# A change to a kernel

A Trainium2 kernel in Tile. Each change is traced through the code before it is run; then its result is given, and at the end why.

## The inputs

From the reference program:

~~~python
kernel_name = 'mk_decoder_postln_d2_seqx_r4_c6a919'
~~~

The reference program's inputs, by name, type and shape:

~~~text
x: float32 [32, 100, 256]
ctx_1024: float32 [32, 361, 256]
mask_BxSxS2_ff1: float32 [32, 100, 361]
mask_BxS2_ff1: float32 [32, 361]
L0_attn_w_qkv: float32 [768, 256]
L0_attn_w_conv1: float32 [256]
L0_xattn_W_k: float32 [256, 256]
L0_xattn_b_k: float32 [256]
L0_xattn_W_o: float32 [256, 256]
L0_xattn_b_o: float32 [256]
L0_ffn_Wg: float32 [256, 1]
L0_ffn_Wq: float32 [256, 256]
L0_ffn_Wk: float32 [256, 256]
L0_ffn_Wv: float32 [256, 256]
L0_ffn_Wo: float32 [256, 256]
L1_attn_Wq: float32 [256, 256]
L1_attn_bq: float32 [256]
L1_attn_Wk: float32 [256, 256]
L1_attn_bk: float32 [256]
L1_attn_Wv: float32 [256, 256]
L1_attn_bv: float32 [256]
L1_attn_Wo: float32 [256, 256]
L1_attn_bo: float32 [256]
L1_xattn_Wq: float32 [256, 256]
L1_xattn_bq: float32 [256]
L1_xattn_Wk: float32 [256, 256]
L1_xattn_bk: float32 [256]
L1_xattn_Wv: float32 [256, 256]
L1_xattn_bv: float32 [256]
L1_xattn_Wo: float32 [256, 256]
L1_xattn_bo: float32 [256]
L1_ffn_w_int8: int32 [256, 256]
L1_ffn_weight_scale: float32 []
L1_ffn_bias: float32 [256]
~~~

## The kernel

This version passes the check below. Parts that the changes do not touch are left out, as marked.

~~~python
import math
from contextlib import ExitStack
import concourse.bass as bass
import concourse.tile as tile
from concourse import mybir
from concourse.masks import make_identity
from concourse._compat import with_exitstack
F32 = mybir.dt.float32
I32 = mybir.dt.int32
AF = mybir.ActivationFunctionType
ALU = mybir.AluOpType
AX = mybir.AxisListType
# ... lines 13 to 18 stand in the diff
TOPK = S // 2
SLOT = 64
HALF_BAND = 64
KC = [(0, 128), (128, 128), (256, 105)]
EPS_LN = 1e-5
# ... lines 24 to 29 left out
def decoder_kernel(ctx: ExitStack, tc: tile.TileContext, a: dict, out: bass.AP):
    nc = tc.nc
    const = ctx.enter_context(tc.tile_pool(name="const", bufs=1))
    wp = ctx.enter_context(tc.tile_pool(name="weights", bufs=1))
    small = ctx.enter_context(tc.tile_pool(name="small", bufs=3))
    mm = ctx.enter_context(tc.tile_pool(name="mm", bufs=4, space=bass.MemoryType.PSUM))
    scp = ctx.enter_context(tc.tile_pool(name="scp", bufs=2, space=bass.MemoryType.PSUM))
    def bank(name):
        return mm.tile([P, 512], F32, tag="mm", name=name)
    ident = const.tile([P, P], F32, name="ident")
    make_identity(nc, ident)
    mhalf = const.tile([P, G], F32, name="mhalf")
    nc.gpsimd.memset(mhalf, -0.5)
    ones = const.tile([P, S], F32, name="ones")
    nc.gpsimd.memset(ones, 1.0)
    band = const.tile([S, S], F32, name="band")
    nc.gpsimd.memset(band, 0.0)
    for sign in (1, -1):
        nc.gpsimd.affine_select(
            out=band, in_=band, compare_op=ALU.is_ge, fill=NEG, base=HALF_BAND,
            pattern=[[sign, S]], channel_multiplier=-sign,
# ... lines 51 to 53 left out
    nc.gpsimd.affine_select(
        out=lower, in_=lower, compare_op=ALU.is_gt, fill=0.0, base=0,
        pattern=[[-1, S]], channel_multiplier=1,
    )
    slot_i = const.tile([S, TOPK], I32, name="slot_i")
    nc.gpsimd.iota(slot_i, pattern=[[1, TOPK]], base=0, channel_multiplier=0)
    slots = const.tile([S, SLOT], F32, name="slots")
    nc.gpsimd.memset(slots, -1.0)
    nc.vector.tensor_copy(slots[:, :TOPK], slot_i)
    blk = const.tile([P, 8, DH], F32, name="blk")
    nc.gpsimd.memset(blk, 1.0)
    nc.gpsimd.affine_select(
        out=blk, in_=blk, compare_op=ALU.is_ge, fill=0.0, base=0,
        pattern=[[-DH, 8], [0, DH]], channel_multiplier=1,
    )
    nc.gpsimd.affine_select(
        out=blk, in_=blk, compare_op=ALU.is_ge, fill=0.0, base=DH - 1,
        pattern=[[DH, 8], [0, DH]], channel_multiplier=-1,
    )
    par = const.tile([P, 2], F32, name="par")
    nc.vector.tensor_reduce(
        par, blk[:, :, 0:1].rearrange("p (q j) o -> p j (q o)", j=2), AX.X, ALU.add
    )
    halves = const.tile([2 * TOPK, 2], F32, name="halves")
    nc.gpsimd.memset(halves, 1.0)
    nc.gpsimd.affine_select(
        out=halves[:, 0:1], in_=halves[:, 0:1], compare_op=ALU.is_ge, fill=0.0, base=TOPK - 1,
        pattern=[[0, 1]], channel_multiplier=-1,
    )
    nc.gpsimd.affine_select(
        out=halves[:, 1:2], in_=halves[:, 1:2], compare_op=ALU.is_ge, fill=0.0, base=-TOPK,
        pattern=[[0, 1]], channel_multiplier=1,
    )
# ... lines 87 to 95 stand in the diff
        nc.scalar.dma_start(t, a[name])
        return t
    def load_row(pool, name):
        t = pool.tile([S, D], F32, name="r_" + name)
        nc.scalar.dma_start(t, a[name].partition_broadcast(S))
# ... lines 101 to 131 stand in the diff
            e = pa.tile([B, n], F32, name="e_" + name)
            s = pa.tile([B, 1], F32, name="s_" + name)
            nc.scalar.activation(e, src, AF.Exp, bias=nm, accum_out=s)
            r = pa.tile([B, 1], F32, name="rs_" + name)
# ... lines 136 to 198 stand in the diff
        pav = bank("pav")
# ... lines 200 to 231 stand in the diff
    bo0 = load_row(wp, "L0_xattn_b_o")
    wgf = load_row(wp, "L0_ffn_Wg")
    wqf = load_w(wp, "wqf", a["L0_ffn_Wq"])
    wkf = load_w(wp, "wkf", a["L0_ffn_Wk"])
    wvf = load_w(wp, "wvf", a["L0_ffn_Wv"])
    wof = load_w(wp, "wof", a["L0_ffn_Wo"])
    wqa = load_w(wp, "wqa", a["L1_attn_WqT"])
    wka = load_w(wp, "wka", a["L1_attn_WkT"])
    wva = load_w(wp, "wva", a["L1_attn_WvT"])
    woa = load_w(wp, "woa", a["L1_attn_WoT"])
    bqa = load_col(wp, "L1_attn_bq")
    bka = load_col(wp, "L1_attn_bk")
    bva = load_row(wp, "L1_attn_bv")
    boa = load_row(wp, "L1_attn_bo")
    b_ffn = load_row(wp, "L1_ffn_bias")
    lseq = wp.tile([B, S2], F32, name="lseq")
    with tc.tile_pool(name="pw", bufs=1) as pw:
        sm = pw.tile([B, S2], F32, name="sm")
        nc.sync.dma_start(sm, a["mask_BxS2_ff1"])
        smc = pw.tile([B, S2], F32, name="smc")
        nc.vector.tensor_scalar_max(smc, sm, LN_MIN)
        nc.scalar.activation(smc, smc, AF.Ln)
        nc.vector.tensor_scalar(sm, sm, 0.0, NEG, ALU.is_equal, ALU.mult)
        nc.vector.tensor_add(lseq, sm, smc)
        wqT = load_w(pw, "wqT1", a["L1_xattn_WqT"])
        wkT1 = load_w(pw, "wkT1", a["L1_xattn_WkT"])
        wvT1 = load_w(pw, "wvT1", a["L1_xattn_WvT"])
        wo1 = load_w(pw, "wo1", a["L1_xattn_Wo"])
# ... lines 260 to 263 left out
        def product(lhs, rhs, name):
            t = wp.tile([P, 2, D], F32, name=name)
            pp = bank("p" + name)
# ... lines 267 to 272 left out
        def product_col(lhs, col, name):
            t = wp.tile([P, 2], F32, name=name)
            pp = bank("p" + name)
            for m in range(2):
                for k in range(2):
                    nc.tensor.matmul(pp[:, m : m + 1], lhs[:, k, chunk(m)], col[:, k : k + 1],
                                     start=(k == 0), stop=(k == 1))
            nc.vector.tensor_copy(t, pp[:, 0:2])
            return t
        wqk1 = product(wqT, wkT1, "wqk1")
        wvo1 = product(wvT1, wo1, "wvo1")
        bqk1 = product_col(wkT1, bq1, "bqk1")
        wqb1 = product_col(wqT, bk1, "wqb1")
        def spread_col(col, name):
            t = pw.tile([P, 2, S], F32, name=name)
            for k in range(2):
                nc.vector.tensor_scalar_mul(t[:, k, :], ones, col[:, k : k + 1])
# ... lines 290 to 294 left out
        bqbk = wp.tile([S, 1], F32, name="bqbk")
        nc.vector.tensor_copy(bqbk, pbb[:S, 0:1])
# ... lines 297 to 300 left out
        bvo1 = wp.tile([S, D], F32, name="bvo1")
        nc.vector.tensor_tensor(bvo1, pbo[:S, :D], bo1, ALU.add)
        wi = pw.tile([P, 2, D], I32, name="wi")
        nc.scalar.dma_start(wi, a["L1_ffn_wT"].rearrange("(k p) o -> p k o", p=P))
        ws = pw.tile([P, 1], F32, name="ws")
# ... lines 306 to 338 stand in the diff
        s = state[g]
        pq = bank("pq_" + name)
        for m in range(2):
# ... lines 342 to 348 stand in the diff
            for m in range(2):
                nc.scalar.activation(qk[:, m, :], pq[:, m * GS : (m + 1) * GS], AF.Identity, bias=b_qk[:, m : m + 1])
        prb = bank("prb_" + name)
        for b in range(G):
            for k in range(2):
                nc.tensor.matmul(prb[:S, b : b + 1], xT[:, k, b * S : (b + 1) * S], row_vec[:, k : k + 1],
                                 start=(k == 0), stop=(k == 1))
        rb = small.tile([S, G], F32, tag="rb", name="rb_" + name)
        if row_const is None:
            nc.vector.tensor_copy(rb, prb[:S, 0:G])
        else:
            nc.vector.tensor_scalar_add(rb, prb[:S, 0:G], row_const)
# ... lines 361 to 367 stand in the diff
            sc = ps[:S, :S2]
# ... lines 369 to 375 stand in the diff
                nc.vector.scalar_tensor_tensor(e, sc, rb[:, b : b + 1], logs[:, b, :], ALU.add, ALU.add)
                nc.vector.tensor_reduce(mx[:, b : b + 1], e, AX.X, ALU.max)
            else:
# ... lines 379 to 396 stand in the diff
        for b in range(G):
            for m in range(2):
# ... lines 399 to 407 stand in the diff
        x = s["x"]
        s["ctxT"] = []
        for b in range(G):
            t = cxp.tile([P, 2, S2], F32, tag="ctxT", name=f"ctxT{g}_{b}")
            for k in range(2):
                pt = bank(f"pc{g}_{b}_{k}")
# ... lines 414 to 419 stand in the diff
        nc.vector.tensor_scalar_max(logs, cm, LN_MIN)
# ... lines 421 to 432 stand in the diff
                nc.scalar.activation(dst[:, :, j, :], src, AF.Copy, scale=par[:, j : j + 1])
            else:
                for m in range(2):
                    nc.vector.tensor_scalar(dst[:, m, j, :], src[:, m, :], bias[:, m : m + 1], par[:, j : j + 1],
                                            ALU.add, ALU.mult)
    def layer0_routed(g):
        s = state[g]
        x = s["x"]
        lg = small.tile([S, G], F32, tag="lg", name=f"lg{g}")
        rank = small.tile([S, G, 2], F32, tag="rank", name=f"rank{g}")
        junk = wk.tile([S, D], F32, tag="junk", bufs=1, name=f"junk{g}")
        wide = wk.tile([S, G, S], F32, tag="wide", bufs=1, name=f"wide{g}")
        pl = bank(f"plg{g}")
        for b in range(G):
            nc.vector.scalar_tensor_tensor(junk, x[:, b, :], 1.0, wgf, ALU.mult, ALU.mult, accum_out=lg[:, b : b + 1])
            nc.gpsimd.tensor_scalar_mul(wide[:, b, :], ones[:S, :], lg[:, b : b + 1])
            nc.tensor.transpose(pl[:S, b * S : (b + 1) * S], wide[:, b, :], ident[:S, :S])
        for b in range(G):
            row = pl[:S, b * S : (b + 1) * S]
            nc.vector.tensor_scalar(junk[:, :S], row, lg[:, b : b + 1], None, ALU.is_gt, ALU.add,
                                    accum_out=rank[:, b, 0:1])
            nc.vector.scalar_tensor_tensor(junk[:, S : 2 * S], row, lg[:, b : b + 1], lower, ALU.is_equal, ALU.mult,
                                           accum_out=rank[:, b, 1:2])
        rk = small.tile([S, G], F32, tag="rk", name=f"rk{g}")
        nc.vector.tensor_reduce(rk, rank, AX.X, ALU.add)
        gate = small.tile([S, G], F32, tag="gate", name=f"gate{g}")
# ... lines 459 to 464 stand in the diff
        psel = bank(f"psel{g}")
# ... lines 466 to 500 stand in the diff
                pv[: 2 * TOPK, b * D : (b + 1) * D].rearrange("p (q j e) -> p q j e", q=8, j=2),
# ... lines 502 to 508 stand in the diff
                r = slice(32 * (2 * h + ii), 32 * (2 * h + ii) + 32)
                for m in range(2):
                    for b in range(G):
                        nc.tensor.matmul(
                            sc[b * SLOT : (b + 1) * SLOT, ii, m * 2 * TOPK : (m + 1) * 2 * TOPK],
                            q[r, m, b * SLOT : (b + 1) * SLOT],
                            kk[r, m, :, b * SLOT : b * SLOT + TOPK], start=True, stop=True,
                        )
            sv = sc[:, :, : 4 * TOPK].rearrange("p i (q n) -> p i q n", n=TOPK)
            mx = small.tile([P, 8], F32, tag="fmx", name=f"fmx{g}_{h}")
            nc.vector.tensor_reduce(mx.rearrange("p (i q) -> p i q", i=2), sv, AX.X, ALU.max)
            e = wk.tile([P, 8, TOPK], F32, tag="fe", name=f"fe{g}_{h}")
            nc.vector.tensor_tensor(
                e.rearrange("p (i q) n -> p i q n", i=2), sv,
# ... lines 523 to 556 stand in the diff
                nc.tensor.matmul(pf[:S, b * D : (b + 1) * D], oT[:, b, m * S : (m + 1) * S], wof[:, m, :],
                                 start=(m == 0), stop=(m == 1))
# ... lines 559 to 569 stand in the diff
            for m in range(2):
# ... lines 571 to 596 stand in the diff
                    r = slice(32 * (2 * h + ii), 32 * (2 * h + ii) + 32)
                    for m in range(2):
                        nc.tensor.matmul(sc[:S, ii, m * GS : (m + 1) * GS], q[r, m, b * S : (b + 1) * S],
                                         kk[r, m, :, b * S : (b + 1) * S], start=True, stop=True)
                e = wk.tile([S, 8, S], F32, tag="ae", name=f"ae{g}_{b}_{h}")
                nc.vector.tensor_tensor(
                    e.rearrange("p (i q) n -> p i q n", i=2),
                    sc[:S, :, : 4 * S].rearrange("p i (q n) -> p i q n", n=S),
                    band.unsqueeze(1).unsqueeze(1).to_broadcast([S, 2, 4, S]), ALU.add,
                )
                mx = small.tile([S, 8], F32, tag="amx", name=f"amx{g}_{b}_{h}")
# ... lines 608 to 650 stand in the diff
            nc.scalar.activation(xn[:, b, :], x[:, b, :], AF.Square, accum_out=ss[:, b : b + 1])
        nc.vector.tensor_scalar(ss, ss, 1.0 / D, EPS_RMS, ALU.mult, ALU.add)
        rs = small.tile([S, G], F32, tag="rms", name=f"rms{g}")
# ... lines 654 to 659 stand in the diff
        qs = small.tile([S, G], F32, tag="qs", name=f"qs{g}")
        nc.vector.reciprocal(qs, am)
        nc.vector.tensor_scalar_mul(qs, qs, 127.0)
        qi = small.tile([S, G], F32, tag="qi", name=f"qi{g}")
        nc.vector.reciprocal(qi, qs)
        for b in range(G):
            nc.vector.tensor_scalar(xn[:, b, :], xn[:, b, :], qs[:, b : b + 1], ROUND, ALU.mult, ALU.add)
# ... lines 667 to 692 stand in the diff
    import concourse.bacc as _bacc
    import concourse.tile as _tile
    from concourse import mybir as _mybir
    from concourse.bass_utils import run_bass_kernel_spmd as _run
    i = {k: _np.asarray(v) for k, v in inputs.items()}
    given = {n: i[n] for n in (
        "x", "ctx_1024", "mask_BxSxS2_ff1", "mask_BxS2_ff1", "L0_attn_w_qkv", "L0_xattn_W_k",
# ... lines 700 to 724 left out
~~~

## The check

Each version is built for the chip and then run in the instruction-level simulator with its race detector on. The run must end, and the outputs must be finite and agree with the reference within bounds. A version can fail by a data race, a semaphore race, a deadlock, NaN or inf, wrong values, a read of memory that it has not written, or a refusal by the build. The simulator fills memory that was never written with NaN and refuses most reads of bytes that still belong to an earlier tile. Tile gives a tile its slot at its first write; tiles of one tag take their slots in the order in which the code first writes them, while other ready work may be reordered; a deadlock over slots is found when the kernel is built.

## Change 1, to the kernel above

~~~diff
--- before.py
+++ after.py
@@ -13,6 +13,7 @@
 B, S, S2, D = 32, 100, 361, 256
 P = 128
 H, DH = 16, 16
+E1 = DH + 1
 G = 2
 NG = B // G
 GS = G * S
@@ -87,9 +88,24 @@
     x_all = const.tile([S, B, D], F32, name="x_all")
     for i in range(0, B, 8):
         nc.sync.dma_start(x_all[:, i : i + 8, :], a["x"][i : i + 8].rearrange("b n d -> n b d"))
-    def load_w(pool, name, src, eng=None):
+    cxp = ctx.enter_context(tc.tile_pool(name="cxp", bufs=4 * G))
+    state: dict = {}
+    def load_group(g):
+        s = state[g] = {"ctx": [], "x": x_all[:, g * G : (g + 1) * G, :]}
+        for b in range(G):
+            bb = g * G + b
+            c = cxp.tile([P, 3, D], F32, tag="ctx", name=f"ctx{bb}")
+            nc.sync.dma_start(c[:, 0:2, :], a["ctx_1024"][bb, 0 : 2 * P].rearrange("(c p) d -> p c d", p=P))
+            nc.sync.dma_start(c[: KC[2][1], 2, :], a["ctx_1024"][bb, 2 * P : S2])
+            s["ctx"].append(c)
+        m = cxp.tile([S, G, S2], F32, tag="cm", bufs=4, name=f"cm{g}")
+        nc.sync.dma_start(m, a["mask_BxSxS2_ff1"][g * G : (g + 1) * G].rearrange("b n k -> n b k"))
+        s["cm"] = m
+    for g in range(4):
+        load_group(g)
+    def load_w(pool, name, src):
         t = pool.tile([P, 2, D], F32, name=name)
-        (eng or nc.scalar).dma_start(t, src.rearrange("(k p) o -> p k o", p=P))
+        nc.scalar.dma_start(t, src.rearrange("(k p) o -> p k o", p=P))
         return t
     def load_col(pool, name):
         t = pool.tile([P, 2], F32, name="c_" + name)
@@ -101,31 +117,41 @@
         return t
     def chunk(m):
         return slice(m * P, (m + 1) * P)
+    agent_tok = wp.tile([B, S], F32, name="agent_tok")
+    agent_v = wp.tile([B, D], F32, name="agent_v")
     with tc.tile_pool(name="pa", bufs=1) as pa:
         wq = load_w(pa, "wq0", a["L0_attn_w_qkv"][0:D])
         w1 = load_col(pa, "L0_attn_w_conv1")
         wkT = load_w(pa, "wkT0", a["L0_attn_wkT"])
         wv = load_w(pa, "wv0", a["L0_attn_w_qkv"][2 * D : 3 * D])
         wvT = load_w(pa, "wvT0", a["L0_attn_wvT"])
+        eye = pa.tile([P, B, B], F32, name="eye")
+        nc.gpsimd.memset(eye, 1.0)
+        nc.gpsimd.affine_select(out=eye, in_=eye, compare_op=ALU.is_equal, fill=0.0, base=0,
+                                pattern=[[1, B], [-1, B]], channel_multiplier=0)
+        w1s = pa.tile([P, 2, S], F32, name="w1s")
+        for k in range(2):
+            nc.vector.tensor_scalar_mul(w1s[:, k, :], ones, w1[:, k : k + 1])
         pu = bank("pu")
-        for m in range(2):
-            for k in range(2):
-                nc.tensor.matmul(pu[:, m : m + 1], wq[:, k, chunk(m)], w1[:, k : k + 1],
-                                 start=(k == 0), stop=(k == 1))
-        u = pa.tile([P, 2], F32, name="u")
-        nc.vector.tensor_copy(u, pu[:, 0:2])
-        xT = pa.tile([P, 2, B * S], F32, name="xT_all")
-        for i in range(0, B, 4):
-            for k in range(2):
-                pt = bank(f"pxT{i}_{k}")
-                for j in range(4):
-                    nc.tensor.transpose(pt[:, j * S : (j + 1) * S], x_all[:, i + j, chunk(k)], ident[:S, :S])
-                if k == 0:
-                    nc.vector.tensor_copy(xT[:, k, i * S : (i + 4) * S], pt[:, : 4 * S])
-                else:
-                    nc.scalar.copy(xT[:, k, i * S : (i + 4) * S], pt[:, : 4 * S])
-        def tok(k, b):
-            return xT[:, k, b * S : (b + 1) * S]
+        for k in range(2):
+            nc.tensor.matmul(pu[:S, :D], w1s[:, k, :], wq[:, k, :], start=(k == 0), stop=(k == 1))
+        u = pa.tile([S, D], F32, name="u")
+        nc.scalar.copy(u, pu[:S, :D])
+        agent = pa.tile([S, B], F32, name="agent")
+        for b in range(B):
+            junk = pa.tile([S, D], F32, tag="junk", bufs=2, name=f"ja{b}")
+            nc.vector.scalar_tensor_tensor(junk, x_all[:, b, :], 1.0, u, ALU.mult, ALU.mult,
+                                           accum_out=agent[:, b : b + 1])
+        agent_s = pa.tile([S, B], F32, name="agent_s")
+        nc.vector.tensor_scalar_mul(agent_s, agent, D ** -0.5)
+        pgt = bank("pgt")
+        nc.tensor.transpose(pgt[:B, :S], agent, ident[:S, :S])
+        ag = pa.tile([B, S], F32, name="ag")
+        nc.vector.tensor_copy(ag, pgt[:B, :S])
+        nc.vector.tensor_sub(ag, ag, ag)
+        nc.scalar.activation(agent_tok, ag, AF.Exp)
+        nc.vector.reciprocal(ag, agent_tok)
+        nc.vector.tensor_mul(agent_tok, agent_tok, ag)
         def softmax_rows(src, n, name):
             nm = pa.tile([B, 1], F32, name="nm_" + name)
             nc.vector.tensor_reduce(nm, src, AX.X, ALU.max, negate=True)
@@ -136,63 +162,43 @@
             nc.vector.reciprocal(r, s)
             nc.vector.tensor_scalar_mul(e, e, r)
             return e
-        pg = bank("pg")
-        for b in range(B):
-            for k in range(2):
-                nc.tensor.matmul(pg[:S, b : b + 1], tok(k, b), u[:, k : k + 1],
-                                 start=(k == 0), stop=(k == 1))
-        agent = pa.tile([S, B], F32, name="agent")
-        nc.vector.tensor_copy(agent, pg[:S, :B])
-        agent_s = pa.tile([S, B], F32, name="agent_s")
-        nc.vector.tensor_scalar_mul(agent_s, agent, D ** -0.5)
-        pgt = bank("pgt")
-        nc.tensor.transpose(pgt[:B, :S], agent, ident[:S, :S])
-        ag = pa.tile([B, S], F32, name="ag")
-        nc.vector.tensor_copy(ag, pgt[:B, :S])
-        nc.vector.tensor_sub(ag, ag, ag)
-        agt = pa.tile([B, S], F32, name="agt")
-        nc.scalar.activation(agt, ag, AF.Exp)
-        agr = pa.tile([B, S], F32, name="agr")
-        nc.vector.reciprocal(agr, agt)
-        nc.vector.tensor_mul(agt, agt, agr)
-        spread = pa.tile([B, B, S], F32, name="spread")
-        nc.vector.tensor_tensor(
-            spread, agt.unsqueeze(1).to_broadcast([B, B, S]),
-            ident[:B, :B].unsqueeze(2).to_broadcast([B, B, S]), ALU.mult,
-        )
+        def columns(rows, name):
+            pt = bank("pt_" + name)
+            for k in range(2):
+                nc.tensor.transpose(pt[:, k * B : (k + 1) * B], rows[:, chunk(k)], ident[:B, :B])
+            c = pa.tile([P, 2, B], F32, name="c_" + name)
+            nc.vector.tensor_copy(c.rearrange("p k b -> p (k b)"), pt[:, : 2 * B])
+            return c
+        def project(rows, w, dst, name):
+            c = columns(rows, name)
+            pp = bank("pp_" + name)
+            for k in range(2):
+                nc.tensor.matmul(pp[:B, :D], c[:, k, :], w[:, k, :], start=(k == 0), stop=(k == 1))
+            if dst is None:
+                return pp[:B, :D]
+            nc.vector.tensor_copy(dst, pp[:B, :D])
+            return dst
         def token_sums(w, name):
+            wd = pa.tile([S, B, B], F32, tag="wd", name="wd_" + name)
+            nc.vector.tensor_tensor(wd, eye[:S], w.unsqueeze(2).to_broadcast([S, B, B]), ALU.mult)
             py = bank("p" + name)
             for b in range(B):
-                for m in range(2):
-                    nc.tensor.matmul(py[:, m * B + b : m * B + b + 1], x_all[:, b, chunk(m)], w[:, b : b + 1],
-                                     start=True, stop=True)
-            y = pa.tile([P, 2, B], F32, name=name)
-            nc.vector.tensor_copy(y.rearrange("p k b -> p (k b)"), py[:, : 2 * B])
+                nc.tensor.matmul(py[:B, :D], wd[:, b, :], x_all[:, b, :], start=(b == 0), stop=(b == B - 1))
+            y = pa.tile([B, D], F32, name=name)
+            nc.vector.tensor_copy(y, py[:B, :D])
             return y
-        yT = token_sums(agent_s, "yT")
-        pl = bank("pl")
-        for k in range(2):
-            nc.tensor.matmul(pl[:B, :D], yT[:, k, :], wkT[:, k, :], start=(k == 0), stop=(k == 1))
-        attn = softmax_rows(pl[:B, :D], D, "attn")
-        pat = bank("pat")
-        for k in range(2):
-            nc.tensor.transpose(pat[:, k * B : (k + 1) * B], attn[:, chunk(k)], ident[:B, :B])
-        attnT = pa.tile([P, 2, B], F32, name="attnT")
-        nc.vector.tensor_copy(attnT.rearrange("p k b -> p (k b)"), pat[:, : 2 * B])
-        ptt = bank("ptt")
-        for m in range(2):
-            for k in range(2):
-                nc.tensor.matmul(ptt[:, m * B : (m + 1) * B], wv[:, k, chunk(m)], attnT[:, k, :],
-                                 start=(k == 0), stop=(k == 1))
-        tT = pa.tile([P, 2, B], F32, name="tT")
-        nc.vector.tensor_copy(tT.rearrange("p k b -> p (k b)"), ptt[:, : 2 * B])
-        pvl = bank("pvl")
-        for b in range(B):
-            for k in range(2):
-                nc.tensor.matmul(pvl[:S, b : b + 1], tok(k, b), tT[:, k, b : b + 1],
-                                 start=(k == 0), stop=(k == 1))
+        attn = softmax_rows(project(token_sums(agent_s, "ya"), wkT, None, "lk"), D, "attn")
+        tv = project(attn, wv, pa.tile([B, D], F32, name="tv"), "tv")
         vl = pa.tile([S, B], F32, name="vl")
-        nc.vector.tensor_copy(vl, pvl[:S, :B])
+        for b0 in range(0, B, 2):
+            pb = bank(f"ptv{b0}")
+            for b in (b0, b0 + 1):
+                nc.tensor.matmul(pb[:S, (b - b0) * D : (b - b0 + 1) * D], ident[:B, b : b + 1].to_broadcast([B, S]), tv,
+                                 start=True, stop=True)
+            for b in (b0, b0 + 1):
+                junk = pa.tile([S, D], F32, tag="junk", bufs=2, name=f"jv{b}")
+                nc.vector.scalar_tensor_tensor(junk, pb[:S, (b - b0) * D : (b - b0 + 1) * D], 1.0, x_all[:, b, :],
+                                               ALU.mult, ALU.mult, accum_out=vl[:, b : b + 1])
         pvt = bank("pvt")
         nc.tensor.transpose(pvt[:B, :S], vl, ident[:S, :S])
         av = softmax_rows(pvt[:B, :S], S, "av")
@@ -200,32 +206,7 @@
         nc.tensor.transpose(pav[:S, :B], av, ident[:B, :B])
         avT = pa.tile([S, B], F32, name="avT")
         nc.vector.tensor_copy(avT, pav[:S, :B])
-        rT = token_sums(avT, "rT")
-        pov = bank("pov")
-        for k in range(2):
-            nc.tensor.matmul(pov[:B, :D], rT[:, k, :], wvT[:, k, :], start=(k == 0), stop=(k == 1))
-        ov = pa.tile([B, D], F32, name="ov")
-        nc.vector.tensor_copy(ov, pov[:B, :D])
-        def layernorm(y, dst):
-            st = small.tile([S, G, 6], F32, tag="st", name="st")
-            mv = small.tile([S, G, 2], F32, tag="mv", name="mv")
-            for b in range(G):
-                nc.vector.bn_stats(st[:, b, :], y[:, b, :])
-                nc.vector.bn_aggr(mv[:, b, :], st[:, b, :])
-            ve = small.tile([S, G], F32, tag="ve", name="ve")
-            nc.vector.tensor_scalar_add(ve, mv[:, :, 1], EPS_LN)
-            rs = small.tile([S, G], F32, tag="rs", name="rs")
-            nc.gpsimd.tensor_tensor(rs, ve, mhalf[:S, :], ALU.pow)
-            for b in range(G):
-                nc.vector.tensor_scalar(dst[:, b, :], y[:, b, :], mv[:, b, 0:1], rs[:, b : b + 1],
-                                        ALU.subtract, ALU.mult)
-        for g in range(NG):
-            pr = bank(f"pr{g}")
-            for b in range(G):
-                nc.tensor.matmul(pr[:S, b * D : (b + 1) * D], spread[:, g * G + b, :], ov, start=True, stop=True)
-            xg = x_all[:, g * G : (g + 1) * G, :]
-            nc.vector.tensor_tensor(xg, pr[:S, :].rearrange("p (b d) -> p b d", b=G), xg, ALU.add)
-            layernorm(xg, xg)
+        project(token_sums(avT, "ra"), wvT, agent_v, "agv")
     wk0 = load_w(wp, "wk0", a["L0_xattn_W_k"])
     bk0 = load_col(wp, "L0_xattn_b_k")
     wo0 = load_w(wp, "wo0", a["L0_xattn_WoT"])
@@ -306,33 +287,43 @@
         nc.scalar.dma_start(ws, a["L1_ffn_weight_scale"].partition_broadcast(P))
         wdq = wp.tile([P, 2, D], F32, name="wdq")
         nc.vector.tensor_scalar_mul(wdq, wi, ws)
-    cxp = ctx.enter_context(tc.tile_pool(name="cxp", bufs=4 * G))
     wk = ctx.enter_context(tc.tile_pool(name="work", bufs=2))
-    state: dict = {}
-    def load_group(g):
-        s = state[g] = {"ctx": [], "x": x_all[:, g * G : (g + 1) * G, :]}
-        for b in range(G):
-            bb = g * G + b
-            c = cxp.tile([P, 3, D], F32, tag="ctx", name=f"ctx{bb}")
-            nc.sync.dma_start(c[:, 0:2, :], a["ctx_1024"][bb, 0 : 2 * P].rearrange("(c p) d -> p c d", p=P))
-            nc.sync.dma_start(c[: KC[2][1], 2, :], a["ctx_1024"][bb, 2 * P : S2])
-            s["ctx"].append(c)
-        m = wk.tile([S, G, S2], F32, tag="cm", name=f"cm{g}")
-        nc.sync.dma_start(m, a["mask_BxSxS2_ff1"][g * G : (g + 1) * G].rearrange("b n k -> n b k"))
-        s["cm"] = m
+    def layernorm(y, dst):
+        st = small.tile([S, G, 6], F32, tag="st", name="st")
+        mv = small.tile([S, G, 2], F32, tag="mv", name="mv")
+        for b in range(G):
+            nc.vector.bn_stats(st[:, b, :], y[:, b, :])
+            nc.vector.bn_aggr(mv[:, b, :], st[:, b, :])
+        ve = small.tile([S, G], F32, tag="ve", name="ve")
+        nc.vector.tensor_scalar_add(ve, mv[:, :, 1], EPS_LN)
+        rs = small.tile([S, G], F32, tag="rs", name="rs")
+        nc.gpsimd.tensor_tensor(rs, ve, mhalf[:S, :], ALU.pow)
+        for b in range(G):
+            nc.vector.tensor_scalar(dst[:, b, :], y[:, b, :], mv[:, b, 0:1], rs[:, b : b + 1],
+                                    ALU.subtract, ALU.mult)
+    def layer0_agent(g):
+        x = state[g]["x"]
+        spread = wk.tile([B, G, S], F32, tag="spread", bufs=1, name=f"spread{g}")
+        for b in range(G):
+            nc.vector.tensor_scalar_mul(spread[:, b, :], agent_tok, ident[:B, g * G + b : g * G + b + 1])
+        pr = bank(f"pr{g}")
+        for b in range(G):
+            nc.tensor.matmul(pr[:S, b * D : (b + 1) * D], spread[:, b, :], agent_v, start=True, stop=True)
+        y = new_y(f"a{g}")
+        nc.vector.tensor_tensor(y, pr[:S, :].rearrange("p (b d) -> p b d", b=G), x, ALU.add)
+        layernorm(y, x)
+        yield
     def transposed(x, name):
         pt = bank("pt_" + name)
         for k in range(2):
             for b in range(G):
                 nc.tensor.transpose(pt[:, k * GS + b * S : k * GS + (b + 1) * S], x[:, b, chunk(k)], ident[:S, :S])
-        t = wk.tile([P, 2, GS], F32, tag="xT", name="xT_" + name)
+        t = wk.tile([P, 2, GS], F32, tag="xT" + name[0], bufs=1, name="xT_" + name)
         nc.scalar.copy(t.rearrange("p k n -> p (k n)"), pt[:, : 2 * GS])
         return t
-    def plus_bias(x, bias, name):
-        t = wk.tile([S, G, D], F32, tag="xb", name="xb_" + name)
-        for b in range(G):
-            nc.gpsimd.tensor_tensor(t[:, b, :], x[:, b, :], bias, ALU.add)
-        return t
+    def add_bias(x, bias):
+        for b in range(G):
+            nc.gpsimd.tensor_tensor(x[:, b, :], x[:, b, :], bias, ALU.add)
     def new_y(name):
         return wk.tile([S, G, D], F32, tag="y", name="y_" + name)
     def cross_attention(g, xT, w_qk, b_qk, row_vec, row_const, logs, scale, w_out, name):
@@ -342,7 +333,7 @@
             for k in range(2):
                 nc.tensor.matmul(pq[:, m * GS : (m + 1) * GS], w_qk[:, k, chunk(m)], xT[:, k, :],
                                  start=(k == 0), stop=(k == 1))
-        qk = wk.tile([P, 2, GS], F32, tag="qk", name="qk_" + name)
+        qk = wk.tile([P, 2, GS], F32, tag="qk" + name[0], bufs=1, name="qk_" + name)
         if b_qk is None:
             nc.scalar.copy(qk.rearrange("p k n -> p (k n)"), pq[:, : 2 * GS])
         else:
@@ -361,7 +352,8 @@
         mx = small.tile([S, G], F32, tag="mx", name="mx_" + name)
         nm = small.tile([S, G], F32, tag="nm", name="nm_" + name)
         sums = small.tile([S, G], F32, tag="sums", name="sums_" + name)
-        po = bank("po_" + name)
+        oT = wk.tile([P, G, 2, S], F32, tag="oT" + name[0], bufs=1, name="oT_" + name)
+        yield
         for b in range(G):
             ctxT = s["ctxT"][b]
             ps = bank(f"ps_{name}_{b}")
@@ -369,7 +361,7 @@
             for k in range(2):
                 nc.tensor.matmul(sc, qk[:, k, b * S : (b + 1) * S], ctxT[:, k, :],
                                  start=(k == 0), stop=(k == 1 and logs is None))
-            e = wk.tile([S, S2], F32, tag="e", name=f"e_{name}_{b}")
+            e = wk.tile([S, S2], F32, tag="e" + name[0], name=f"e_{name}_{b}")
             if logs is not None:
                 bb = g * G + b
                 nc.tensor.matmul(sc, ident[:B, bb : bb + 1].to_broadcast([B, S]), lseq, start=False, stop=True)
@@ -379,18 +371,21 @@
                 nc.vector.tensor_scalar(e, sc, rb[:, b : b + 1], None, ALU.add, ALU.max, accum_out=mx[:, b : b + 1])
             nc.vector.tensor_scalar_mul(nm[:, b : b + 1], mx[:, b : b + 1], -scale)
             nc.scalar.activation(e, e, AF.Exp, bias=nm[:, b : b + 1], scale=scale, accum_out=sums[:, b : b + 1])
+            yield
             pt = bank(f"pe_{name}_{b}")
             for i, (k0, n) in enumerate(KC):
                 nc.tensor.transpose(pt[:n, i * S : (i + 1) * S], e[:, k0 : k0 + n], ident[:S, :S])
-            eT = wk.tile([P, 3, S], F32, tag="eT", name=f"eT_{name}_{b}")
+            eT = wk.tile([P, 3, S], F32, tag="eT" + name[0], name=f"eT_{name}_{b}")
             nc.vector.tensor_copy(eT[:, 0:2, :], pt[:, 0 : 2 * S].rearrange("p (c n) -> p c n", c=2))
             nc.vector.tensor_copy(eT[: KC[2][1], 2, :], pt[: KC[2][1], 2 * S : 3 * S])
-            for m in range(2):
-                o = po[:, (b * 2 + m) * S : (b * 2 + m + 1) * S]
+            yield
+            po = bank(f"po_{name}_{b}")
+            for m in range(2):
+                o = po[:, m * S : (m + 1) * S]
                 for i, (k0, n) in enumerate(KC):
                     nc.tensor.matmul(o, s["ctx"][b][:n, i, chunk(m)], eT[:n, i, :], start=(i == 0), stop=(i == 2))
-        oT = wk.tile([P, G, 2, S], F32, tag="oT", bufs=1, name="oT_" + name)
-        nc.scalar.copy(oT.rearrange("p b m n -> p (b m n)"), po[:, : 2 * GS])
+            nc.scalar.copy(oT[:, b, :, :].rearrange("p m n -> p (m n)"), po[:, : 2 * S])
+            yield
         rinv = small.tile([S, G], F32, tag="rinv", name="rinv_" + name)
         nc.vector.reciprocal(rinv, sums)
         pf = bank("pf_" + name)
@@ -399,9 +394,9 @@
                 nc.tensor.matmul(pf[:S, b * D : (b + 1) * D], oT[:, b, m, :], w_out[:, m, :],
                                  start=(m == 0), stop=(m == 1))
         return pf, rinv
-    def residual(pf, rinv, xb, y):
-        for b in range(G):
-            nc.vector.scalar_tensor_tensor(y[:, b, :], pf[:S, b * D : (b + 1) * D], rinv[:, b : b + 1], xb[:, b, :],
+    def residual(pf, rinv, x, y):
+        for b in range(G):
+            nc.vector.scalar_tensor_tensor(y[:, b, :], pf[:S, b * D : (b + 1) * D], rinv[:, b : b + 1], x[:, b, :],
                                            ALU.mult, ALU.add)
     def layer0_cross(g):
         s = state[g]
@@ -414,6 +409,7 @@
                 for i, (k0, n) in enumerate(KC):
                     nc.tensor.transpose(pt[:, k0 : k0 + n], s["ctx"][b][:n, i, chunk(k)], ident[:n, :n])
                 nc.scalar.copy(t[:, k, :], pt[:, :S2])
+                yield
             s["ctxT"].append(t)
         cm = s["cm"]
         logs = wk.tile([S, G, S2], F32, tag="logs", bufs=1, name=f"logs{g}")
@@ -421,12 +417,15 @@
         nc.scalar.activation(logs, logs, AF.Ln)
         nc.vector.tensor_scalar(cm, cm, 0.0, NEG, ALU.is_equal, ALU.mult)
         nc.gpsimd.tensor_tensor(logs, logs, cm, ALU.add)
+        yield
         xT = transposed(x, f"c{g}")
-        xb = plus_bias(x, bo0, f"c{g}")
-        pf, rinv = cross_attention(g, xT, wk0, None, bk0, None, logs, 1.0, wo0, f"c{g}")
+        add_bias(x, bo0)
+        yield
+        pf, rinv = yield from cross_attention(g, xT, wk0, None, bk0, None, logs, 1.0, wo0, f"c{g}")
         y = new_y(f"c{g}")
-        residual(pf, rinv, xb, y)
+        residual(pf, rinv, x, y)
         layernorm(y, x)
+        yield
     def split_heads(src, dst, bias, n):
         for j in range(2):
             if bias is None:
@@ -459,6 +458,7 @@
         nc.scalar.activation(gate, lg, AF.Exp, scale=-1.0)
         nc.vector.tensor_scalar_add(gate, gate, 1.0)
         nc.vector.reciprocal(gate, gate)
+        yield
         selT = wk.tile([S, G, SLOT], F32, tag="selT", bufs=1, name=f"selT{g}")
         for b in range(G):
             nc.vector.tensor_scalar(selT[:, b, :], slots, rk[:, b : b + 1], None, ALU.is_equal)
@@ -466,35 +466,38 @@
         nc.tensor.transpose(psel[:, :S], selT.rearrange("p b r -> p (b r)"), ident[:S, :S])
         sel = wk.tile([P, S], F32, tag="sel", bufs=1, name=f"sel{g}")
         nc.vector.tensor_copy(sel, psel[:, :S])
+        yield
         NS = G * SLOT
         px = bank(f"pxs{g}")
         for k in range(2):
             for b in range(G):
                 nc.tensor.matmul(px[:, k * NS + b * SLOT : k * NS + (b + 1) * SLOT], x[:, b, chunk(k)], selT[:, b, :],
                                  start=True, stop=True)
-        xs = wk.tile([P, 2, NS], F32, tag="xs", name=f"xs{g}")
+        xs = wk.tile([P, 2, NS], F32, tag="xs", bufs=1, name=f"xs{g}")
         nc.scalar.copy(xs.rearrange("p k n -> p (k n)"), px[:, : 2 * NS])
-        xd = wk.tile([P, 2 * G, 2, TOPK], F32, tag="xd", name=f"xd{g}")
+        xd = wk.tile([P, 2 * G, 2, TOPK], F32, tag="xd", bufs=1, name=f"xd{g}")
         kept = xs.rearrange("p k (b r) -> p (k b) r", r=SLOT)[:, :, :TOPK]
         for j in range(2):
             nc.gpsimd.tensor_copy(xd[:, :, j, :], kept)
+        yield
         pqk = bank(f"pqk{g}")
         for i, w in enumerate((wqf, wkf)):
             for m in range(2):
                 for k in range(2):
                     nc.tensor.matmul(pqk[:, (2 * i + m) * NS : (2 * i + m + 1) * NS], w[:, k, chunk(m)], xs[:, k, :],
                                      start=(k == 0), stop=(k == 1))
-        q = wk.tile([P, 2, NS], F32, tag="fq", name=f"fq{g}")
+        q = wk.tile([P, 2, NS], F32, tag="fq", bufs=1, name=f"fq{g}")
         nc.vector.tensor_copy(q.rearrange("p m n -> p (m n)"), pqk[:, : 2 * NS])
-        kk = wk.tile([P, 2, 2, NS], F32, tag="fk", name=f"fk{g}")
+        kk = wk.tile([P, 2, 2, NS], F32, tag="fk", bufs=1, name=f"fk{g}")
         split_heads(pqk[:, 2 * NS : 4 * NS].rearrange("p (m n) -> p m n", m=2), kk, None, NS)
+        yield
         pv = bank(f"pvf{g}")
         for b in range(G):
             for k in range(2):
                 nc.tensor.matmul(pv[: 2 * TOPK, b * D : (b + 1) * D],
                                  xd[:, k * G + b, :, :].rearrange("p j r -> p (j r)"), wvf[:, k, :],
                                  start=(k == 0), stop=(k == 1))
-        v = wk.tile([2 * TOPK, G, 8, 2, DH + 1], F32, tag="fv", name=f"fv{g}")
+        v = wk.tile([2 * TOPK, G, 8, 2, DH + 1], F32, tag="fv", bufs=1, name=f"fv{g}")
         for b in range(G):
             nc.vector.tensor_tensor(
                 v[:, b, :, :, :DH],
@@ -502,7 +505,8 @@
                 halves.unsqueeze(1).unsqueeze(3).to_broadcast([2 * TOPK, 8, 2, DH]), ALU.mult,
             )
             nc.gpsimd.tensor_copy(v[:, b, :, :, DH], halves.unsqueeze(1).to_broadcast([2 * TOPK, 8, 2]))
-        pav = bank(f"pavf{g}")
+        yield
+        o = wk.tile([P, 2, 2, 4, DH], F32, tag="fo", bufs=1, name=f"fo{g}")
         for h in range(2):
             sc = scp.tile([P, 2, 512], F32, tag="sc", name=f"fs{g}_{h}")
             for ii in range(2):
@@ -523,34 +527,41 @@
                 mx.rearrange("p (i q) -> p i q", i=2).unsqueeze(3).to_broadcast([P, 2, 4, TOPK]), ALU.subtract,
             )
             nc.scalar.activation(e, e, AF.Exp, scale=DH ** -0.5)
+            yield
             pt = bank(f"pft{g}_{h}")
             for t in range(4):
                 nc.tensor.transpose(pt[: 2 * TOPK, t * P : (t + 1) * P],
                                     e[:, 2 * t : 2 * t + 2, :].rearrange("p j n -> p (j n)"), ident)
             eT = wk.tile([2 * TOPK, 4, P], F32, tag="feT", name=f"feT{g}_{h}")
             nc.scalar.copy(eT.rearrange("p t n -> p (t n)"), pt[: 2 * TOPK, :])
+            yield
+            pav = bank(f"pavf{g}_{h}")
             for ii in range(2):
                 for m in range(2):
-                    t, pair = 2 * ii + m, 4 * m + 2 * h + ii
+                    pair = 4 * m + 2 * h + ii
                     for b in range(G):
                         nc.tensor.matmul(
-                            pav[b * SLOT : (b + 1) * SLOT, pair * 2 * (DH + 1) : (pair + 1) * 2 * (DH + 1)],
-                            eT[:, t, b * SLOT : (b + 1) * SLOT],
+                            pav[b * SLOT : (b + 1) * SLOT, (2 * m + ii) * 2 * E1 : (2 * m + ii + 1) * 2 * E1],
+                            eT[:, 2 * ii + m, b * SLOT : (b + 1) * SLOT],
                             v[:, b, pair, :, :].rearrange("p j e -> p (j e)"), start=True, stop=True,
                         )
-        ov = pav[:, : H * (DH + 1)].rearrange("p (h e) -> p h e", h=H)
-        ri = small.tile([P, H], F32, tag="fri", name=f"fri{g}")
-        nc.vector.reciprocal(ri, ov[:, :, DH])
-        o = wk.tile([P, H, DH], F32, tag="fo", bufs=1, name=f"fo{g}")
-        nc.vector.tensor_tensor(o, ov[:, :, :DH], ri.unsqueeze(2).to_broadcast([P, H, DH]), ALU.mult)
+            ov = pav[:, : 8 * E1].rearrange("p (m q e) -> p m q e", m=2, q=4)
+            ri = small.tile([P, 8], F32, tag="fri", name=f"fri{g}_{h}")
+            nc.vector.reciprocal(ri.rearrange("p (m q) -> p m q", m=2), ov[:, :, :, DH])
+            nc.vector.tensor_tensor(
+                o[:, :, h, :, :], ov[:, :, :, :DH],
+                ri.rearrange("p (m q) -> p m q", m=2).unsqueeze(3).to_broadcast([P, 2, 4, DH]), ALU.mult,
+            )
+            yield
         pb = scp.tile([P, 2, 512], F32, tag="sc", name=f"pb{g}")
-        of = o.rearrange("p h e -> p (h e)")
+        of = o.rearrange("p m h q e -> p (m h q e)")
         for b in range(G):
             r = slice(b * SLOT, (b + 1) * SLOT)
             for m in range(2):
                 nc.tensor.matmul(pb[:, b, m * S : (m + 1) * S], of[r, chunk(m)], sel[r, :], start=True, stop=True)
         oT = wk.tile([P, G, 2 * S], F32, tag="foT", bufs=1, name=f"foT{g}")
         nc.scalar.copy(oT, pb[:, :, : 2 * S])
+        yield
         pf = bank(f"pff{g}")
         for b in range(G):
             for m in range(2):
@@ -559,11 +570,13 @@
         y = new_y(f"f{g}")
         residual(pf, gate, x, y)
         layernorm(y, x)
+        yield
     def layer1_self(g):
         s = state[g]
         x = s["x"]
         xT = transposed(x, f"s{g}")
-        xb = plus_bias(x, boa, f"s{g}")
+        add_bias(x, boa)
+        yield
         pq = bank(f"psq{g}")
         pk = bank(f"psk{g}")
         for w, pp in ((wqa, pq), (wka, pk)):
@@ -571,26 +584,28 @@
                 for k in range(2):
                     nc.tensor.matmul(pp[:, m * GS : (m + 1) * GS], w[:, k, chunk(m)], xT[:, k, :],
                                      start=(k == 0), stop=(k == 1))
-        q = wk.tile([P, 2, GS], F32, tag="aq", name=f"aq{g}")
+        q = wk.tile([P, 2, GS], F32, tag="aq", bufs=1, name=f"aq{g}")
         for m in range(2):
             nc.scalar.activation(q[:, m, :], pq[:, m * GS : (m + 1) * GS], AF.Identity, bias=bqa[:, m : m + 1])
-        kk = wk.tile([P, 2, 2, GS], F32, tag="ak", name=f"ak{g}")
+        kk = wk.tile([P, 2, 2, GS], F32, tag="ak", bufs=1, name=f"ak{g}")
         split_heads(pk[:, : 2 * GS].rearrange("p (m n) -> p m n", m=2), kk, bka, GS)
+        yield
         pv = bank(f"psv{g}")
         for b in range(G):
             for k in range(2):
                 nc.tensor.matmul(pv[:S, b * D : (b + 1) * D], xT[:, k, b * S : (b + 1) * S], wva[:, k, :],
                                  start=(k == 0), stop=(k == 1))
-        v = wk.tile([S, G, H, DH + 1], F32, tag="av", name=f"av{g}")
+        v = wk.tile([S, G, H, DH + 1], F32, tag="av", bufs=1, name=f"av{g}")
         nc.gpsimd.memset(v[:, :, :, DH : DH + 1], 1.0)
         for b in range(G):
             nc.vector.tensor_tensor(
                 v[:, b, :, :DH], pv[:S, b * D : (b + 1) * D].rearrange("p (h e) -> p h e", h=H),
                 bva.rearrange("p (h e) -> p h e", h=H), ALU.add,
             )
+        yield
         o = wk.tile([S, G, D], F32, tag="ao", bufs=1, name=f"ao{g}")
         for b in range(G):
-            pav = bank(f"pava{g}_{b}")
+            oh = o[:, b, :].rearrange("p (m h q e) -> p m h q e", m=2, h=2, q=4)
             for h in range(2):
                 sc = scp.tile([P, 2, 512], F32, tag="sc", name=f"as{g}_{b}_{h}")
                 for ii in range(2):
@@ -608,43 +623,57 @@
                 nc.vector.tensor_reduce(mx, e, AX.X, ALU.max)
                 nc.gpsimd.tensor_tensor(e, e, mx.unsqueeze(2).to_broadcast([S, 8, S]), ALU.subtract)
                 nc.scalar.activation(e, e, AF.Exp, scale=DH ** -0.5)
+                yield
+                eTs = []
                 for ii in range(2):
                     pt = bank(f"pat{g}_{b}_{h}_{ii}")
                     for t in range(4):
                         nc.tensor.transpose(pt[:S, t * S : (t + 1) * S], e[:, 4 * ii + t, :], ident[:S, :S])
-                    eT = wk.tile([S, 4, S], F32, tag="aeT", name=f"aeT{g}_{b}_{h}_{ii}")
+                    eT = wk.tile([S, 4, S], F32, tag="aeT", bufs=4, name=f"aeT{g}_{b}_{h}_{ii}")
                     nc.scalar.copy(eT.rearrange("p t n -> p (t n)"), pt[:S, : 4 * S])
-                    for t in range(4):
-                        head = 8 * (t // 2) + 2 * (2 * h + ii) + t % 2
-                        nc.tensor.matmul(pav[:S, head * (DH + 1) : (head + 1) * (DH + 1)], eT[:, t, :],
-                                         v[:, b, head, :], start=True, stop=True)
-            ov = pav[:S, : H * (DH + 1)].rearrange("p (h e) -> p h e", h=H)
-            ri = small.tile([S, H], F32, tag="ari", name=f"ari{g}_{b}")
-            nc.vector.reciprocal(ri, ov[:, :, DH])
-            nc.vector.tensor_tensor(o[:, b, :].rearrange("p (h e) -> p h e", h=H), ov[:, :, :DH],
-                                    ri.unsqueeze(2).to_broadcast([S, H, DH]), ALU.mult)
+                    eTs.append(eT)
+                    yield
+                pav = bank(f"pava{g}_{b}_{h}")
+                for ii in range(2):
+                    for m in range(2):
+                        for j in range(2):
+                            n = 4 * m + 2 * ii + j
+                            head = 8 * m + 4 * h + 2 * ii + j
+                            nc.tensor.matmul(pav[:S, n * E1 : (n + 1) * E1], eTs[ii][:, 2 * m + j, :],
+                                             v[:, b, head, :], start=True, stop=True)
+                ov = pav[:S, : 8 * E1].rearrange("p (m q e) -> p m q e", m=2, q=4)
+                ri = small.tile([S, 8], F32, tag="ari", name=f"ari{g}_{b}_{h}")
+                nc.vector.reciprocal(ri.rearrange("p (m q) -> p m q", m=2), ov[:, :, :, DH])
+                nc.vector.tensor_tensor(
+                    oh[:, :, h, :, :], ov[:, :, :, :DH],
+                    ri.rearrange("p (m q) -> p m q", m=2).unsqueeze(3).to_broadcast([S, 2, 4, DH]), ALU.mult,
+                )
+                yield
         oT = transposed(o, f"o{g}")
+        yield
         pf = bank(f"pfs{g}")
         for b in range(G):
             for k in range(2):
                 nc.tensor.matmul(pf[:S, b * D : (b + 1) * D], oT[:, k, b * S : (b + 1) * S], woa[:, k, :],
                                  start=(k == 0), stop=(k == 1))
         y = new_y(f"s{g}")
-        nc.vector.tensor_tensor(y, pf[:S, :].rearrange("p (b d) -> p b d", b=G), xb, ALU.add)
+        nc.vector.tensor_tensor(y, pf[:S, :].rearrange("p (b d) -> p b d", b=G), x, ALU.add)
         layernorm(y, x)
+        yield
     def layer1_cross(g):
         s = state[g]
         x = s["x"]
         xT = transposed(x, f"d{g}")
-        xb = plus_bias(x, bvo1, f"d{g}")
-        pf, rinv = cross_attention(g, xT, wqk1, bqk1, wqb1, bqbk, None, D ** -0.5, wvo1, f"d{g}")
+        add_bias(x, bvo1)
+        yield
+        pf, rinv = yield from cross_attention(g, xT, wqk1, bqk1, wqb1, bqbk, None, D ** -0.5, wvo1, f"d{g}")
         y = new_y(f"d{g}")
-        residual(pf, rinv, xb, y)
+        residual(pf, rinv, x, y)
         layernorm(y, x)
+        yield
     def layer1_ffn(g):
         s = state.pop(g)
         x = s["x"]
-        xb = plus_bias(x, b_ffn, f"q{g}")
         ss = small.tile([S, G], F32, tag="ss", name=f"ss{g}")
         xn = wk.tile([S, G, D], F32, tag="xn", bufs=1, name=f"xn{g}")
         for b in range(G):
@@ -654,6 +683,8 @@
         nc.gpsimd.tensor_tensor(rs, ss, mhalf[:S, :], ALU.pow)
         for b in range(G):
             nc.vector.tensor_scalar_mul(xn[:, b, :], x[:, b, :], rs[:, b : b + 1])
+        add_bias(x, b_ffn)
+        yield
         am = small.tile([S, G], F32, tag="am", name=f"am{g}")
         nc.vector.tensor_reduce(am, xn, AX.X, ALU.max, apply_absolute_value=True)
         nc.vector.tensor_scalar_max(am, am, EPS_ACT)
@@ -667,26 +698,38 @@
         nc.vector.tensor_scalar(xn, xn, ROUND, 127.0, ALU.subtract, ALU.min)
         for b in range(G):
             nc.vector.tensor_scalar(xn[:, b, :], xn[:, b, :], -128.0, qi[:, b : b + 1], ALU.max, ALU.mult)
+        yield
         xT = transposed(xn, f"q{g}")
+        yield
         pf = bank(f"pfq{g}")
         for b in range(G):
             for k in range(2):
                 nc.tensor.matmul(pf[:S, b * D : (b + 1) * D], xT[:, k, b * S : (b + 1) * S], wdq[:, k, :],
                                  start=(k == 0), stop=(k == 1))
         y = new_y(f"q{g}")
-        nc.vector.tensor_tensor(y, pf[:S, :].rearrange("p (b d) -> p b d", b=G), xb, ALU.add)
+        nc.vector.tensor_tensor(y, pf[:S, :].rearrange("p (b d) -> p b d", b=G), x, ALU.add)
         z = wk.tile([S, G, D], F32, tag="z", bufs=1, name=f"z{g}")
         layernorm(y, z)
+        yield
         nc.gpsimd.dma_start(out[g * G : (g + 1) * G].rearrange("b n d -> n b d"), z)
-    stages = [layer0_cross, layer0_routed, layer1_self, layer1_cross, layer1_ffn]
-    lag = [0, 1, 2, 3, 3]
-    load_group(0)
-    for t in range(NG + lag[-1]):
-        if t + 1 < NG:
-            load_group(t + 1)
-        for n in sorted(range(len(stages)), key=lambda n: (-lag[n], n)):
-            if 0 <= t - lag[n] < NG:
-                stages[n](t - lag[n])
+    def in_turn(*parts):
+        def chain(g):
+            for part in parts:
+                yield from part(g)
+        return chain
+    done = object()
+    def prefetch(g):
+        if g + 4 < NG:
+            load_group(g + 4)
+        yield
+    lanes = [
+        in_turn(layer0_agent, layer0_cross), layer0_routed, layer1_self,
+        in_turn(layer1_cross, prefetch, layer1_ffn),
+    ]
+    for step in range(NG + len(lanes) - 1):
+        running = [lane(step - n) for n, lane in enumerate(lanes) if 0 <= step - n < NG][::-1]
+        while running:
+            running = [r for r in running if next(r, done) is not done]
 _OUT = ((B, S, D), "float32")
 def kernel(**inputs):
     import numpy as _np
~~~

### Trace

1. The diff, in order.
- `E1 = 17` is added.
- `cxp`, `state` and `load_group` move ahead of `pa`; `cm` moves from `wk` to `cxp` with `bufs=4`; four groups are loaded at once.
- `agent_tok` and `agent_v` are new in `wp`.
- The `pa` block is rewritten: `eye`, `w1s`, row-form `u`, `agent` by accumulator, `columns`, `project`, `token_sums`, `vl`.
- The eager agent loop becomes `layer0_agent(g)` with tag `spread`.
- `plus_bias` becomes in-place `add_bias`; the tags `xT`, `qk`, `oT`, `e`, `eT` gain `name[0]`; many become `bufs=1`.
- `po` and `pav` are split into more PSUM tiles.
- Stages become generators, interleaved by `lanes`.

2. Agent values. `w1s[:, k, :]` is w1 repeated over S, so `pu[:S, :D]` holds w1ᵀ·wq in every row, the old u laid out as rows. `agent[:, b]` sums x·u along D, the old dot product. `eye` keeps 1 where i − j = 0, so `wd[s,b,j]` = w[s,b] when j = b. The 32 matmuls into `py[:B, :D]`, start at b=0 and stop at b=31, put sample b's sum in row b; every other row receives zeros. Nothing else starts a group in that bank between them, because `py` has its own bank. The old column result thus arrives as rows, and `columns` transposes [32,128] pieces to [128,32]. `project` then gives rows·w: wkT, wv and wvT keep their old roles.

3. `vl`: `ident[:B, b:b+1].to_broadcast([B, S])` against `tv` yields tv[b,:] on 100 rows. Two outputs at columns 0..255 and 256..511 fill one bank. Does the second `start=True` harm the first? The Trainium skill's PSUM page says that flag clears bits, not data, and neither result accumulates again. The VectorE op takes one PSUM tensor, `pb`, plus SBUF `x_all`, which is allowed.

4. First writers. `agent_tok` is written by `activation(agent_tok, ag, AF.Exp)`, then multiplied by its reciprocal; `agent_v` is written by `project(..., agent_v, "agv")`. Both live in `wp`, so closing `pa` leaves them. `spread[:, b, :]` masks all rows except g·2+b, so `pr` equals agent_tok[bb,s]·agent_v[bb,d], as before. In `x`, only `layer0_agent` now adds it, once per group, after `pa` has read the raw `x_all`.

5. In-place bias. In `layer0_cross`, `layer1_self` and `layer1_cross`, `transposed(x, ...)` precedes `add_bias`, and later projections read `xT`. In `layer1_ffn`, both the Square pass and `xn = x*rs` precede it. The residual then reads x plus bias, the former `xb`. Values agree, and the write-after-read is a tile dependency.

6. Slots of `cxp`. `ctx` has 8 slots: groups 0..3 fill them. At step 3, lane 3 runs group 0; `prefetch(0)` follows its `layer1_cross` and loads group 4. Lane 0 needs group 4 at step 4. A middle trip: step 10 has lane 3 on group 7 loading 11, used at step 11. Group 15 is loaded by `prefetch(11)` at step 14. `ctxT` also has 8: at step 4 group 4 takes group 0's pair, last read at step 3. `cm` has 4, with group 0's last read at step 0. `state.pop(g)` follows the last use of `s["ctx"]`.

7. Do generators hold a PSUM slot across a yield and starve another lane? `pq`/`prb` are drained before the first yield, `ps` into `e`, `pe` into `eT`, `po` into `oT`; `pf` is returned and consumed by `residual` with no yield between. In the routed stage `pl`, `psel`, `px`, `pqk`, `pv`, `pt`, `pav` and scp's `sc`, `pb` are each finished inside a segment. In `layer1_self`, `pt` is copied before each yield and `pav` is normalized before its own. At most two `mm` banks of four are open in code order.

8. SBUF tiles across yields. `rb`, `mx`, `nm`, `sums` are shared by lanes 0 and 3, two live against `bufs=3`. `e`, `eT`, `qk`, `oT`, `xT` separate by letter: c and d, plus s, o, q. `aeT` holds two against four. `y` never crosses a yield. Other `bufs=1` tags belong to one lane, and each step drains all lanes. Slot waits therefore always point backwards in code order.

9. Head order. Routed: pair = 4m+2h+ii is stored at local 2m+ii, so q = 2ii+j and head = 8m+4h+q, which is `o`'s (m h q e). Check m=1,h=1,ii=0,j=1: pair 6, head 13, slot (1,1,1) = 8+4+1 = 13. Self: e's index 4ii+2m+j is read through `eTs[ii][:, 2m+j]`, and n = 4m+2ii+j matches. Output width 8·17 = 136 floats, inside a bank.

10. SBUF space, in bytes padded to 32.
- const: 32768 for `x_all` plus 2848 = 35616, taking `lower` as [S,S].
- wp: 35872 over the named tiles.
- small: 736·3 = 2208.
- cxp: 24576 + 23296 + 11648 = 59520.
- work: spread 800, xT 8000, y 4096, qk 3200, oT 3200, e 5888, eT 4864, logs 2912 make 32960; the routed tags 20544, to 53504; self tags 21824, to 75328; xn and z 4096, to 79424.
- Total 212640. The SBUF page gives about 208 KiB usable, about 212,800 bytes. It fits by about 200 bytes.
Lines 260–263 are left out; a 1 KiB row placed in `wp` there would overturn the sum, but nothing printed shows it. `pa` (about 27 KiB) and `pw` close before `work` opens.

11. PSUM: `mm` 4 banks, `scp` 2×2 banks, 8 in all, unchanged. New operands: GpSimd ops read only SBUF (`add_bias`, `eye`); the 4-dimension `oh[:, :, h, :, :]` has three free dims, like the score `tensor_tensor`. `affine_select` with `is_equal` is a new compare for that call; the Trainium skill does not say anything about it.

12. Forecast: values, slot order and PSUM lifetimes all close. The riskiest new access is the group-4 `ctx` load into group 0's slots, closed by `in_turn(layer1_cross, prefetch, layer1_ffn)`. The remaining doubt is the thin SBUF margin, which would show as a build refusal. A pass is expected.

Verdict before the run: it passes the check (chance of passing: 75 in 100).

### Result

The version passed the check.

## Why change 1 passed

A near version deadlocked:

~~~text
DeadlockException: Deadlock detected!
Tile spread5_2936 (needed by I-2937, InstTensorScalarPtr from kernel.py::308) is waiting for a slot of tag 'spread' of pool 'work' (bufs=1); all of that tag's slots are held by spread4_2267.
Tile ctx10_2228 (needed by I-2229, InstDMACopy from kernel.py::98) is waiting for a slot of tag 'ctx' of pool 'cxp' (bufs=8); all of that tag's slots are held by ctx2_121, ctx3_124, ctx4_729, ctx5_732, ctx6_1038, ctx7_1041, ctx8_1559, ctx9_1562.
Tile xb_q0_1956 (needed by I-1957, InstTensorTensor from kernel.py::328) is waiting for a slot of tag 'xb' of pool 'work' (bufs=2); all of that tag's slots are held by xb_c3_1864, xb_s1_1584.
[cut]
~~~

From that version to this one (the hunks that bear on the fault; 6 others are left out):

~~~diff
--- before.py
+++ after.py
@@ -310,5 +310,4 @@
         for b in range(G):
             nc.tensor.matmul(pr[:S, b * D : (b + 1) * D], spread[:, b, :], agent_v, start=True, stop=True)
-        yield
         y = new_y(f"a{g}")
         nc.vector.tensor_tensor(y, pr[:S, :].rearrange("p (b d) -> p b d", b=G), x, ALU.add)
@@ -320,12 +319,10 @@
             for b in range(G):
                 nc.tensor.transpose(pt[:, k * GS + b * S : k * GS + (b + 1) * S], x[:, b, chunk(k)], ident[:S, :S])
-        t = wk.tile([P, 2, GS], F32, tag="xT", name="xT_" + name)
+        t = wk.tile([P, 2, GS], F32, tag="xT" + name[0], bufs=1, name="xT_" + name)
         nc.scalar.copy(t.rearrange("p k n -> p (k n)"), pt[:, : 2 * GS])
         return t
-    def plus_bias(x, bias, name):
-        t = wk.tile([S, G, D], F32, tag="xb", name="xb_" + name)
-        for b in range(G):
-            nc.gpsimd.tensor_tensor(t[:, b, :], x[:, b, :], bias, ALU.add)
-        return t
+    def add_bias(x, bias):
+        for b in range(G):
+            nc.gpsimd.tensor_tensor(x[:, b, :], x[:, b, :], bias, ALU.add)
     def new_y(name):
         return wk.tile([S, G, D], F32, tag="y", name="y_" + name)
@@ -397,9 +394,8 @@
                 nc.tensor.matmul(pf[:S, b * D : (b + 1) * D], oT[:, b, m, :], w_out[:, m, :],
                                  start=(m == 0), stop=(m == 1))
-        yield
         return pf, rinv
-    def residual(pf, rinv, xb, y):
-        for b in range(G):
-            nc.vector.scalar_tensor_tensor(y[:, b, :], pf[:S, b * D : (b + 1) * D], rinv[:, b : b + 1], xb[:, b, :],
+    def residual(pf, rinv, x, y):
+        for b in range(G):
+            nc.vector.scalar_tensor_tensor(y[:, b, :], pf[:S, b * D : (b + 1) * D], rinv[:, b : b + 1], x[:, b, :],
                                            ALU.mult, ALU.add)
     def layer0_cross(g):
@@ -424,9 +420,9 @@
         yield
         xT = transposed(x, f"c{g}")
-        xb = plus_bias(x, bo0, f"c{g}")
+        add_bias(x, bo0)
         yield
         pf, rinv = yield from cross_attention(g, xT, wk0, None, bk0, None, logs, 1.0, wo0, f"c{g}")
         y = new_y(f"c{g}")
-        residual(pf, rinv, xb, y)
+        residual(pf, rinv, x, y)
         layernorm(y, x)
         yield
@@ -581,5 +576,5 @@
         x = s["x"]
         xT = transposed(x, f"s{g}")
-        xb = plus_bias(x, boa, f"s{g}")
+        add_bias(x, boa)
         yield
         pq = bank(f"psq{g}")
@@ -663,5 +658,5 @@
                                  start=(k == 0), stop=(k == 1))
         y = new_y(f"s{g}")
-        nc.vector.tensor_tensor(y, pf[:S, :].rearrange("p (b d) -> p b d", b=G), xb, ALU.add)
+        nc.vector.tensor_tensor(y, pf[:S, :].rearrange("p (b d) -> p b d", b=G), x, ALU.add)
         layernorm(y, x)
         yield
@@ -670,9 +665,9 @@
         x = s["x"]
         xT = transposed(x, f"d{g}")
-        xb = plus_bias(x, bvo1, f"d{g}")
+        add_bias(x, bvo1)
         yield
         pf, rinv = yield from cross_attention(g, xT, wqk1, bqk1, wqb1, bqbk, None, D ** -0.5, wvo1, f"d{g}")
         y = new_y(f"d{g}")
-        residual(pf, rinv, xb, y)
+        residual(pf, rinv, x, y)
         layernorm(y, x)
         yield
@@ -680,5 +675,4 @@
         s = state.pop(g)
         x = s["x"]
-        xb = plus_bias(x, b_ffn, f"q{g}")
         ss = small.tile([S, G], F32, tag="ss", name=f"ss{g}")
         xn = wk.tile([S, G, D], F32, tag="xn", bufs=1, name=f"xn{g}")
@@ -690,4 +684,5 @@
         for b in range(G):
             nc.vector.tensor_scalar_mul(xn[:, b, :], x[:, b, :], rs[:, b : b + 1])
+        add_bias(x, b_ffn)
         yield
         am = small.tile([S, G], F32, tag="am", name=f"am{g}")
@@ -713,5 +708,5 @@
                                  start=(k == 0), stop=(k == 1))
         y = new_y(f"q{g}")
-        nc.vector.tensor_tensor(y, pf[:S, :].rearrange("p (b d) -> p b d", b=G), xb, ALU.add)
+        nc.vector.tensor_tensor(y, pf[:S, :].rearrange("p (b d) -> p b d", b=G), x, ALU.add)
         z = wk.tile([S, G, D], F32, tag="z", bufs=1, name=f"z{g}")
         layernorm(y, z)
@@ -724,8 +719,13 @@
         return chain
     done = object()
-    lanes = [in_turn(layer0_agent, layer0_cross), layer0_routed, layer1_self, in_turn(layer1_cross, layer1_ffn)]
+    def prefetch(g):
+        if g + 4 < NG:
+            load_group(g + 4)
+        yield
+    lanes = [
+        in_turn(layer0_agent, layer0_cross), layer0_routed, layer1_self,
+        in_turn(layer1_cross, prefetch, layer1_ffn),
+    ]
     for step in range(NG + len(lanes) - 1):
-        if 1 <= step < NG - 1:
-            load_group(step + 1)
         running = [lane(step - n) for n, lane in enumerate(lanes) if 0 <= step - n < NG][::-1]
         while running:
~~~

The place most likely to break is a tile held across yields while other lanes take slots of the same tag. The near version's `plus_bias` wrote a tile of tag `xb`, `bufs=2`, in each of three lanes, and each tile stayed live until that stage's final add.

At step 3, counting rounds from 1, `xb_q0` is first written in round 11. The message shows both slots held by `xb_c3` and `xb_s1`. Their last reads are the adds that write `y_c3` (round 17) and `y_s1` (round 21). `y_q0` comes in round 14, and its add reads `xb_q0`.

Tiles of one tag are first written in code order, so `y_c3` and `y_s1` wait behind `y_q0`, which waits for `xb_q0`, which waits for their slots. The `xb` wait is printed. The `y` edge is not printed; it rests on the rule that tiles of one tag are first written in code order. The `spread5` and `ctx10` waits belong to later steps and are likely consequences.

Here `nc.gpsimd.tensor_tensor(x[:, b, :], x[:, b, :], bias, ALU.add)` updates `x` in place after every reader of the plain value, and the final add reads `x`. No `xb` slot exists. `y` is written and consumed by `layernorm(y, x)` or `layernorm(y, z)` without a yield between.

On a chip. No chip run of this version is shown, and a pass in the simulator leaves that open.

The trace in hindsight. The forecast was right. Step 5 decided it: in-place bias keeps the values, and no `xb` tile is held across a yield. Step 5 names `xb` only as a value and neither it nor step 8 counts the slots of its tag, and step 12 ranks the group-4 `ctx` load as riskiest, whereas the near run's printed `xb` wait points to the bias tile.

Step 10's "`pa` (about 27 KiB)" is false: its tiles add up to 26688 bytes, about 26 KiB, which changes nothing. Its main sum recounts to 212640, which leaves a margin of about 200 bytes.

The pass settles that margin, for which step 10 rested on lines left out, and the build's acceptance of `is_equal` in step 11.

To carry over. When stages become interleaved generators, list every tile live across a yield by tag, count the lanes that hold one at once against `bufs`, and check whether its release needs a tile of another tag whose turn comes after the waiter's. This rests on the rule that tiles of one tag are first written in code order.
